# A change to a kernel

A Trainium2 kernel in raw Bass. Each change is traced through the code before it is run; then its result is given, and at the end why.

## The inputs

From the reference program:

~~~python
kernel_name = 'mk_xattn_seq_d2_seqx_r4_7a4cc7'
~~~

The reference program's inputs, by name, type and shape:

~~~text
x: float32 [2, 1024, 256]
ctx_768: float32 [2, 77, 192]
L0_xattn_wq1: float32 [256, 1024]
L0_xattn_wk1: float32 [256, 1024]
L0_xattn_wv1: float32 [256, 1024]
L0_xattn_wo1: float32 [1024, 256]
L0_xattn_bo1: float32 [256]
L0_xattn_wq2: float32 [256, 1024]
L0_xattn_wk2: float32 [192, 1024]
L0_xattn_wv2: float32 [192, 1024]
L0_xattn_wo2: float32 [1024, 256]
L0_xattn_bo2: float32 [256]
L0_xattn_w_ff1: float32 [256, 2048]
L0_xattn_b_ff1: float32 [2048]
L0_xattn_w_ff2: float32 [1024, 256]
L0_xattn_b_ff2: float32 [256]
L0_xattn_g1: float32 [256]
L0_xattn_b1: float32 [256]
L0_xattn_g2: float32 [256]
L0_xattn_b2: float32 [256]
L0_xattn_g3: float32 [256]
L0_xattn_b3: float32 [256]
L1_xattn_ln1_g: float32 [256]
L1_xattn_ln1_b: float32 [256]
L1_xattn_ln2_g: float32 [256]
L1_xattn_ln2_b: float32 [256]
L1_xattn_ln3_g: float32 [256]
L1_xattn_ln3_b: float32 [256]
L1_xattn_sa_wq: float32 [256, 1024]
L1_xattn_sa_wk: float32 [256, 1024]
L1_xattn_sa_wv: float32 [256, 1024]
L1_xattn_sa_wo: float32 [1024, 256]
L1_xattn_sa_bo: float32 [256]
L1_xattn_ca_wq: float32 [256, 1024]
L1_xattn_ca_wk: float32 [192, 1024]
L1_xattn_ca_wv: float32 [192, 1024]
L1_xattn_ca_wo: float32 [1024, 256]
L1_xattn_ca_bo: float32 [256]
L1_xattn_ff_w1: float32 [256, 2048]
L1_xattn_ff_b1: float32 [2048]
L1_xattn_ff_w2: float32 [1024, 256]
L1_xattn_ff_b2: float32 [256]
~~~

## The kernel

This version passes the check below. Parts that the changes do not touch are left out, as marked.

~~~python
import collections
from contextlib import ExitStack
import numpy as np
import concourse.bass as bass
from concourse import mybir
from concourse.alu_op_type import AluOpType as ALU
F32 = mybir.dt.float32
F16 = mybir.dt.float16
ACT = mybir.ActivationFunctionType
AX = mybir.AxisListType
P = 128
BATCH, TOKENS, DIM = 2, 1024, 256
# ... lines 13 to 19 left out
PAIRS = HEADS // 2
TILES = TOKENS // P
KC = DIM // P
BLK = 512
BLKS = TOKENS // BLK
# ... lines 25 to 30 left out
HALF = TILES // 2
KEY_STEPS = TILES // 2
# ... lines 33 to 35 left out
GROUPS = TILES // 2
# ... lines 37 to 41 left out
X_STEPS = X_TILES
X_ALL = BLKS * X_STEPS
X_RING, X_LAG = 4, 2
X_PARTS = [(i, h) for i in range(X_TILES) for h in range(X_HEADS)
           if h * CTX < i * X_STRIDE + X_ROWS and (h + 1) * CTX > i * X_STRIDE + (1 if i else 0)]
PEAK_GROUPS = [(0, 6), (6, 5), (11, 5)]
PEAKS_ROUND = 2 * (HALF * len(PEAK_GROUPS) + 1)
# ... lines 49 to 52 left out
def x_parts(j):
    half, i = divmod(j, X_TILES)
    out = []
    for n, (tile, h) in enumerate(X_PARTS):
        if tile == i:
            tiles = [t for t, other in X_PARTS if other == h]
            out.append((half * len(X_PARTS) + n, half * X_HEADS + h, tile == tiles[0], tile == tiles[-1]))
# ... lines 60 to 85 left out
X_LATER = [(HALF + t, g) for t in range(HALF) for g in range(len(PEAK_GROUPS))]
Step = collections.namedtuple("Step", "kind step par head ahead")
PEAK = ("max",)
HIGH = ("q", "k", "v", "merge", "ck", "cm", "cv")
def take(step):
    return Step("take", (step.kind, step.step), step.par, step.head, step.ahead)
# ... lines 92 to 97 left out
SCORE_RING, PEAK_RING, HIGH_RING = 2, 2, 1
MOVES = 12
def queries(par, ahead):
    return [Step("q", b, par, 0, ahead) for b in range(BLKS)]
def key_blocks(par, ahead):
    return [Step("k", b, par, 0, ahead) for b in range(BLKS)]
def values(par, ahead):
    return [Step("v", b, par, 0, ahead) for b in range(2)]
def maxima(par, head):
    first = [Step("arrive", 0, par, 0, 0)] if head == 0 else []
    tiles = [[Step("max", (t, h), par, head, 0) for h in range(BLKS)] for t in range(TILES)]
    tiles[0] = first + tiles[0]
    for half in range(2):
# ... lines 111 to 120 stand in the diff
    return [Step("polish" if s in polished(unit) else "refine", s, par, head, 0)]
def value(s, par, head):
    out = [Step("value", s, par, head, 0)]
    if s % KEY_STEPS == KEY_STEPS - 1:
        out.append(Step("gather", s // KEY_STEPS, par, head, 0))
    return out
def self_unit(pair, head):
    par, last, first = pair % 2, pair == PAIRS - 1, pair == 0
    nxt, behind = (((par, 1), (1 - par, 0)), ((1 - par, 0), (1 - par, 1)))[head]
    prv = (par, 0) if head == 1 else (1 - par, 1)
    before = head == 1 or not first
    after = (1 - head) if last else 2
    peaks_of = maxima(*nxt)[1:] if after else [[]] * (TILES - 1)
    peaks_of.append(maxima(*behind)[0] if after > 1 else [])
    second = SHIFT_STEPS[1]
    if first and head == 0:
        peaks_of, second = first_peaks(), HALF - 1
    placed = collections.defaultdict(list)
    if not last and head == 0:
        placed[0] = [Step("start", 0, 1 - par, 0, 1)]
        for at, step in zip((0, 1, 2, 4), queries(1 - par, 1) + key_blocks(1 - par, 1)):
            placed[at].append(step)
    elif not last:
        for at, step in zip((1, 3), values(1 - par, 1)):
            placed[at].append(step)
    if head == 1 and not first:
        for at, h in ((4, 0), (6, 1)):
            placed[at].append(Step("merge", h, 1 - par, 0, -1))
    if head == 0:
        placed[5].append(Step("ck", 0, par, 0, 0))
        placed[7].append(Step("cm", 0, par, 0, 0))
    else:
        placed[5].append(Step("cv", 0, par, 0, 0))
    loads = collections.defaultdict(list)
    if head == 0:
        if pair + 2 <= PAIRS:
            loads[1].append(Step("fetch", ("S", pair + 2), par, 0, 0))
        if pair < 6:
            loads[1].append(Step("split", ("W", pair), par, 0, 0))
        elif pair == 6:
            loads[3].append(Step("bias", 0, par, 0, 0))
        if pair == 1:
            loads[0].append(Step("reload", 0, par, 0, 0))
        loads[6].append(Step("fetch", ("C", pair + 1), par, 0, 0))
    else:
        if pair + 2 <= PAIRS:
            loads[3].append(Step("split", ("S", pair + 2), par, 0, 0))
        loads[7].append(Step("split", ("C", pair + 1), par, 0, 0))
        if pair < 5:
            loads[7].append(Step("fetch", ("W", pair + 1), par, 0, 0))
    out = [Step("unit", 0, par, head, 0)]
    for s in range(TILES):
        peaks = [step for step in peaks_of[s] if step.kind == "max"]
        if s == SHIFT_STEPS[0] and after:
            out.append(Step("shift", 0, *nxt, 0))
        elif s == second:
            out.append(Step("shift", 1, par, head, 0))
# ... lines 178 to 181 left out
        out.append(Step("score", s, par, head, 0))
# ... lines 183 to 189 left out
        if s >= LAG:
            out += value(s - LAG, par, head)
        elif before:
            out += value(TILES - LAG + s, *prv)
        if spread[2]:
            out += spread[2] + ends
    return out
def mark(name):
    return Step("mark", name, 0, 0, 0)
# ... lines 199 to 211 stand in the diff
    out += low(TILES - 1, par, 1, HEADS - 1) + taken([Step("merge", 0, par, 0, 0)]) + [mark("merge0")]
    for s in range(TILES - LAG, TILES):
        out += value(s, par, 1) + [mark(f"value{s}")]
    return out + taken([Step("merge", 1, par, 0, 0)])
STEPS = self_steps()
ALL = collections.Counter(s.kind for s in STEPS)
HIGHS = sum(ALL[k] for k in HIGH)
class Pace:
    def __init__(self, phase_round):
# ... lines 221 to 223 left out
    def walk(self, do, until=None):
        while self.next < len(STEPS):
            s = STEPS[self.next]
            self.next += 1
            if s.kind == "mark":
# ... lines 229 to 244 left out
    def tiles(self, step):
        return self.n("unit", times=TILES) + (step.step + 1 - self.back(step) * TILES)
    def shifts(self, step):
        return self.round * ALL["shift"] + 2 * self.here("unit") - (1 if step.step < KEY_STEPS else 0)
# ... lines 249 to 259 left out
def build(nc, io):
    ctx = ExitStack()
    with ctx:
# ... lines 263 to 355 left out
        first_loaded = [sem(f"first_loaded{p}") for p in range(GROUPS)]
# ... lines 357 to 375 left out
        norm_ready = sem("norm_ready")
        turned_full = sem("turned_full")
        turned_out = sem("turned_out")
        norm_split = sem("norm_split")
# ... lines 380 to 382 left out
        a = collections.namedtuple("Sems", names)(*[sem(f"self_{n}") for n in names.split()])
        xpeak_full = sem("xpeak_full")
        xpeak_free = sem("xpeak_free")
        xscores_full = sem("xscores_full")
# ... lines 387 to 409 left out
        def hold(eng, sem_, value):
            eng.wait_ge(sem_, value)
            eng.sem_inc(held, 1)
        @block.sync
        def _(sp):
# ... lines 415 to 437 left out
            def attention(g):
# ... lines 439 to 456 left out
                def do(step, pair):
# ... lines 458 to 471 left out
                    elif step.kind == "shift":
                        sp.wait_ge(a.shift_combined, pace.n("shift") + 1)
# ... lines 474 to 500 left out
            for g in range(ROUNDS):
# ... lines 502 to 504 left out
                for s, (block_, pair) in enumerate(X_MERGES[:X_LAID]):
                    sp.wait_ge(xlay_low, g * X_LAID + s + 1)
                    for part in range(2):
                        sp.dma_start_transpose(oT[part][:, pair, block_ * BLK:(block_ + 1) * BLK]
                                               .rearrange("p (t q) -> p t q", q=P),
                                               lay(s, part)).then_inc(xlaid[s % X_BUFFERS], 16)
# ... lines 511 to 521 left out
            for p in range(GROUPS):
                sp.wait_ge(y_free, (ROUNDS * 3 - 1) * TILES + 2 * (p + 1) + 2)
                tiles = slice(2 * p, 2 * (p + 1))
                sp.dma_start(io["out"][(ROUNDS - 1) % BATCH, 2 * p * P:2 * (p + 1) * P, :]
                             .rearrange("(t p) d -> p t d", p=P), x[:, tiles, :]).then_inc(x_stored, 16)
            sp.wait_ge(x_stored, (ROUNDS - 1 + GROUPS) * 16 + CREDIT)
        @block.gpsimd
        def _(pool):
# ... lines 530 to 571 left out
            def context_low():
                hold(pool, ctx_high, 2 * BATCH)
                for b in range(BATCH):
                    high, low = [t[:, :, :].rearrange("p c n -> p (c n)") for t in cT[b]]
                    last = pool.tensor_tensor(low, c32[:, 2 * b * CTX_COLS:2 * (b + 1) * CTX_COLS], high, ALU.subtract)
                last.then_inc(ctx_split, 1)
            splits = [1]
            def split(source, high, low, done):
                i = splits[0]
                splits[0] += 1
                e = i % 2
                hold(pool, raw_loaded[e], (i // 2 + 1) * 16)
                pool.tensor_scalar(high, source(e), W_SCALE, 1.0, ALU.mult, ALU.mult)
                pool.tensor_scalar(source(e), source(e), W_SCALE, 1.0, ALU.mult, ALU.mult)\
                    .then_inc(raw_scaled[e], 1)
                pool.wait_ge(raw_scaled[e], i // 2 + (1 if e else 0))
                pool.tensor_tensor(low, source(e), high, ALU.subtract).then_inc(raw_used[e], 1)
                pool.drain().then_inc(done, 1)
            def split_pair(kind):
                high, low = [wp[kind][:, part, :, :].rearrange("p s n -> p (s n)") for part in range(2)]
                split(lambda e: raw[e][:, 0:6 * P], high, low, self_split if kind == "S" else cross_split)
            def split_piece(n):
                at = n % 8
                high, low = [w[:, at * PIECE:(at + 1) * PIECE] for w in wide]
                split(lambda e: raw[e][:, :], high, low, piece_split)
            def norm(index, p):
                two = slice(2 * p, 2 * p + 2)
                pool.wait_ge(moments_ready, index * TILES + 2 * (p + 1))
                pool.tensor_tensor(var_eps[:, two], mean_var[:, two, 1], eps[:, :], ALU.add)\
                    .then_inc(var_ready, 1)
                pool.wait_ge(var_ready, index * GROUPS + (p + 1))
                pool.tensor_tensor(rstd[:, two], var_eps[:, two], minus_half[:, :], ALU.pow)\
                    .then_inc(rstd_ready, 1)
            def add_bias(index, row):
                if row:
                    pool.wait_ge(norm_ready, index * TILES + TILES)
                else:
                    hold(pool, rows_loaded, (index // (3 * BATCH) + 1) * 16)
                    pool.wait_ge(x_loaded, (index // 3 + 1) * 16)
                pool.tensor_tensor(x[:, :, :], x[:, :, :],
                                   rows[:, row, :].unsqueeze(1).to_broadcast([P, TILES, DIM]), ALU.add)\
                    .then_inc(bias_added, 1)
            def attention(g):
                pace = Pace(g)
                def do(step, pair):
                    if step.kind == "split":
                        kind, n = step.step
                        if kind == "W":
                            if g and n == 0:
                                hold(pool, y_full, g * (3 * TILES) - TILES)
                            elif g and n == 2:
                                hold(pool, up_full, g * (BLKS * FF_CHUNKS))
                            split_piece(n)
                        elif n < PAIRS or g + 1 < ROUNDS:
                            hold(pool, a.work_full, pace.n(*HIGH))
                            split_pair(kind)
                    elif step.kind == "bias":
                        add_bias(g * 3, 0)
                    elif step.kind == "polish":
                        slot = pace.slot(step)
                        pool.wait_ge(a.exp_done, pace.tiles(step) + SCORE_RING)
# ... lines 633 to 635 left out
            def cross(g):
                def polish(n):
                    slot = n % X_RING
                    pool.wait_ge(xexp_done, g * X_ALL + n + 1)
# ... lines 640 to 645 left out
                for n in range(X_ALL + X_LAG):
# ... lines 647 to 649 left out
                    if n < X_ALL and x_by_pool(n):
                        polish(n)
                    if n == 1:
                        add_bias(g * 3 + 1, 1)
                    elif n == 3:
                        hold(pool, y_full, g * (3 * TILES) + TILES)
                        split_piece(8)
                    elif n == 6:
                        split_piece(9)
            pool.sem_inc(bias_added, CREDIT)
            second_rows()
            for p in range(GROUPS):
                norm(0, p)
            constants()
            mask_rows()
            context_low()
            split_pair("C")
            for g in range(ROUNDS):
                attention(g)
                for p in range(GROUPS):
                    norm(g * 3 + 1, p)
# ... lines 671 to 683 stand in the diff
            pe.sem_inc(a.probs_used, RING)
            def three(out, left, right, first, last):
                pe.matmul(out, left[0], right[0], start=first, stop=False)
                pe.matmul(out, left[0], right[1], start=False, stop=False)
                return pe.matmul(out, left[1], right[0], start=False, stop=last)
            def attention(g):
                pace = Pace(g)
                b = g % BATCH
                def bank():
                    n = pace.here(*HIGH)
                    if n >= len(first_high):
                        pe.wait_ge(a.work_free, pace.n(*HIGH) + HIGH_RING)
                    elif n >= 4:
                        pe.wait_ge(a.work_free, pace.n(*HIGH) - 3 + HIGH_RING)
# ... lines 698 to 703 left out
                def weight(kind, c, column):
                    return [wp[kind][:, part, column + (c if column == 0 else 2 * c), :] for part in range(2)]
                def do(step, pair):
# ... lines 707 to 709 left out
                    elif step.kind in ("q", "k"):
                        if pace.here("start") == 1:
                            pe.wait_ge(norm_split, g * 3 * GROUPS + 2 * (s + 1))
                        out = bank()
                        for c in range(KC):
                            last = three(out[:, :], weight("S", c, 0 if step.kind == "q" else 2),
                                         [hT[part][:, c, s * BLK:(s + 1) * BLK] for part in range(2)],
                                         c == 0, c == KC - 1)
                        last.then_inc(a.work_full, 1)
                    elif step.kind == "v":
                        out = bank()
                        for i in range(4):
                            t = 4 * s + i
                            for c in range(KC):
                                last = three(out[:, i * P:(i + 1) * P],
                                             [hT[part][:, c, t * P:(t + 1) * P] for part in range(2)],
                                             weight("S", c, 3), c == 0, c == KC - 1)
                        last.then_inc(a.work_full, 1)
                    elif step.kind == "ck":
                        pe.wait_ge(cross_split, pace.n("ck") + 1)
                        out = bank()
                        for c in range(2):
                            last = three(out[:, 0:CTX], weight("C", c, 2),
                                         [cT[b][part][:, c, 0:CTX] for part in range(2)], c == 0, c == 1)
                        last.then_inc(a.work_full, 1)
                    elif step.kind == "cm":
                        out = bank()
                        for c in range(KC):
                            last = three(out[:, c * 2 * CTX:(c + 1) * 2 * CTX], weight("C", c, 0),
                                         [kd[part][:, :] for part in range(2)], True, True)
                        last.then_inc(a.work_full, 1)
                    elif step.kind == "cv":
                        out = bank()
                        for k, i in enumerate(sorted({i for i, h in X_PARTS if h // 2 == pair % HALF})):
                            cols = slice(x_offset(i), x_offset(i) + X_ROWS)
                            for c in range(2):
                                last = three(out[0:X_ROWS, k * P:(k + 1) * P],
                                             [cT[b][part][:, c, cols] for part in range(2)],
# ... lines 748 to 751 left out
                    elif step.kind == "max":
# ... lines 753 to 756 left out
                        first_query = t // HALF * BLK + t % HALF
                        pe.matmul(out[:, :], qa[par][head][:, first_query:first_query + (P - 1) * HALF + 1:HALF],
                                  ka[par][head][:, h * BLK:(h + 1) * BLK], start=True, stop=True)\
                            .then_inc(a.peak_full, 1)
                    elif step.kind == "score":
                        if pace.here("score") == 0:
                            pe.wait_ge(a.work_free, g * HIGHS + len(first_high) + HIGH_RING)
# ... lines 764 to 780 left out
                    elif step.kind == "value":
                        slot = pace.here("value") % RING
                        pe.wait_ge(a.polished if pace.polished(step) else a.refined, pace.lows(step))
                        first = s % KEY_STEPS == 0
                        if first:
                            pe.wait_ge(a.outs_free, pace.n("gather") + 1)
                        for i, k in enumerate([2 * (s % KEY_STEPS) + i for i in range(2)]):
                            v = vals[par][:, k, head, :]
                            for t in range(HALF):
# ... lines 790 to 807 left out
            def project(index, t, w, turned=None, last_merge=None, beside=None):
                out = y_bank(index, t)
                pe.wait_ge(y_free, index * TILES + (t + 1))
                for c in range(PAIRS):
                    if turned is not None and c >= PAIRS - X_TURNED:
                        pe.wait_ge(xmerge_free, turned + c - (PAIRS - X_TURNED) + 1)
                    if last_merge is not None and c == PAIRS - 1:
                        pe.wait_ge(a.work_free, last_merge)
# ... lines 816 to 822 left out
            def turn(index, p):
                pe.wait_ge(norm_ready, index * TILES + 2 * (p + 1))
                if index or p >= 2:
                    pe.wait_ge(turned_out, index * GROUPS + (p - 1))
                for c in range(KC):
                    for i in range(2):
                        last = pe.transpose(turn_bank(index, p)[:, (2 * c + i) * P:(2 * c + i + 1) * P],
                                            xn[:, (2 * p + i) % 4, c * P:(c + 1) * P], ident[:, :])
                last.then_inc(turned_full, 1)
            def cross(g, walk):
# ... lines 833 to 847 left out
                def peak(t, group):
                    h0, n = PEAK_GROUPS[group]
                    if group == 0 and t % 2 == 0:
                        pe.wait_ge(turned_out, (index + 1) * GROUPS + t // 2 + 1)
# ... lines 852 to 856 left out
                def shift(block_):
# ... lines 858 to 866 left out
                def score(n, beside):
# ... lines 868 to 871 left out
                    if n >= 2:
                        pe.wait_ge(xexp_done, g * X_ALL + n - 1)
                    if d == 0:
                        pe.wait_ge(norm_split, (index + 1) * GROUPS + 2 * (block_ + 1))
# ... lines 876 to 892 left out
                    last.then_inc(xscores_full, 1)
                def value(n):
# ... lines 895 to 898 left out
                    if n == 0:
                        pe.wait_ge(turned_out, (index + 2) * GROUPS)
                    for i in range(2):
                        for part, head, starts, ends in x_parts(2 * d + i):
# ... lines 903 to 906 left out
                            v = xv[0:X_ROWS, part, :]
                            for t in range(HALF):
# ... lines 909 to 921 left out
                def merge(block_, pair):
# ... lines 923 to 925 left out
                    for t in range(HALF):
# ... lines 927 to 929 left out
                first, second = (g + 1) * HIGHS - 1 + HIGH_RING, (g + 1) * HIGHS + HIGH_RING
# ... lines 931 to 934 left out
                project(index, 0, 0, last_merge=first)
# ... lines 936 to 941 left out
                turn(index + 1, 0)
                project(index, 4, 0, last_merge=second)
                turn(index + 1, 1)
# ... lines 945 to 950 left out
                turn(index + 1, 2)
                for t in range(2, HALF):
# ... lines 953 to 955 left out
                for n in range(X_ALL):
                    beside = {}
                    if n == 0:
                        beside[1] = shift, (0,)
                    elif n == X_LATER_STEPS + 1:
                        beside[0] = shift, (1,)
                    if n == 1:
                        turn(index + 1, 3)
                    for k in X_LATER_AT.get(n, ()):
                        beside[k] = peak, next(later)
                    score(n, beside)
                    if n >= X_LAG:
                        value(n - X_LAG)
                value(X_ALL - 2)
                pe.wait_ge(piece_split, g * PIECES + 8)
                pe.wait_ge(xexp_done, g * X_ALL + X_ALL - 1)
                for buffer in range(X_BUFFERS):
                    hold(pe, xlaid[buffer], x_laid(g, buffer, PAIRS))
                project(index + 1, 0, 0)
                value(X_ALL - 1)
# ... lines 976 to 981 left out
                for buffer in range(X_BUFFERS):
                    hold(pe, xlaid[buffer], x_laid(g, buffer))
                project(index + 1, 4, 0, turned=g * X_TURNED)
                turn(index + 2, 0)
                project(index + 1, 5, 0)
                turn(index + 2, 1)
                project(index + 1, 6, 0)
                project(index + 1, 7, 0)
            def feed_forward(g, ahead):
# ... lines 991 to 993 left out
                for n in range(BLKS * FF_CHUNKS):
                    s, m = divmod(n, FF_CHUNKS)
                    if m == 0:
                        pe.wait_ge(norm_split, index * GROUPS + 2 * (s + 1))
                    if n == 1:
                        pe.wait_ge(y_free, index * TILES + 2)
                    pe.wait_ge(inner_ready, base + (n + 1))
                    for half in (1, 0):
                        out = four[2 * ((n + 1) % 2) + half]
                        for c in range(KC):
                            at = (2 + 2 * c + half) * PIECE + m * P
                            last = three(out, [wide[part][:, at:at + P] for part in range(2)],
                                         [hT[part][:, c, s * BLK:(s + 1) * BLK] for part in range(2)],
                                         c == 0, c == KC - 1)
# ... lines 1008 to 1015 stand in the diff
                        ahead("k0")
                        turn(index + 1, 2)
# ... lines 1018 to 1033 stand in the diff
                            ahead(name)
            pe.wait_ge(consts_ready, 4)
            for p in range(GROUPS):
                turn(0, p)
            walk = attention(0)
            walk("shift")
            pe.wait_ge(consts_ready, 10 + 2 * len(X_PARTS))
            pe.wait_ge(ones_ready, 2)
            hold(pe, ctx_split, 1)
            for g in range(ROUNDS):
# ... lines 1044 to 1047 left out
        def _(act):
            act.sem_inc(a.exp_done, SCORE_RING)
            def attention(g):
# ... lines 1051 to 1054 left out
                def do(step, pair):
# ... lines 1056 to 1087 left out
                    elif step.kind == "cv":
                        out = bank()
                        mine = [(n, i, h) for n, (i, h) in enumerate(X_PARTS) if h // 2 == pair % HALF]
                        for n, i, h in mine:
                            at = (i - mine[0][1]) * P + h % 2 * DH
                            last = act.activation(xv[0:X_ROWS, pair // HALF * len(X_PARTS) + n, DH:2 * DH],
# ... lines 1094 to 1105 left out
            def norm(index, p, chunks=range(KC)):
                k, l = index % 3, index // (3 * BATCH)
                if 0 in chunks:
                    act.wait_ge(turned_full, index * GROUPS + (p + 1))
                    if index or p >= 2:
                        act.wait_ge(norm_split, index * GROUPS + (p - 1))
                for c in chunks:
                    source = turn_bank(index, p)[:, 2 * c * P:2 * (c + 1) * P]
                    gain = params[:, l, 2 * k * KC + c:2 * k * KC + c + 1]
                    bias = params[:, l, (2 * k + 1) * KC + c:(2 * k + 1) * KC + c + 1]
                    act.activation(hT[0][:, c, 2 * p * P:2 * (p + 1) * P], source, ACT.Identity,
                                   bias=bias, scale=gain)
                    last = act.activation(t32[:, p % 2, c, :], source, ACT.Identity,
                                          bias=bias, scale=gain)
                if KC - 1 in chunks:
                    last.then_inc(turned_out, 1)
            def cross(g):
                done = [g * X_TURNED]
                def merge(block_, pair):
                    s = block_ * PAIRS + pair
                    if s < X_LAID:
                        act.wait_ge(xouts_free, g * BLKS * HEADS + 2 * (s + 1))
                        if x_laid(g, s % X_BUFFERS, s):
                            hold(act, xlaid[s % X_BUFFERS], x_laid(g, s % X_BUFFERS, s))
# ... lines 1130 to 1135 left out
                def exponential(n):
                    act.wait_ge(xscores_full, g * X_ALL + n + 1)
# ... lines 1138 to 1147 left out
                for n in range(X_ALL + X_LAG + 1):
                    for m in x_merges(n):
                        merge(*m)
                    if n < X_ALL:
                        exponential(n)
            def feed_forward(g, ahead):
# ... lines 1154 to 1160 left out
                for n in range(BLKS * FF_CHUNKS):
# ... lines 1162 to 1164 left out
                    act.activation(gelu32[:, n % 2, :], four[2 * ((n + 1) % 2) + 1], ACT.Gelu, scale=W_BACK,
                                   bias=params[:, l, 6 * KC + FF_CHUNKS + m:6 * KC + FF_CHUNKS + m + 1])\
                       .then_inc(gelu_ready, 1)
                    if n < 2:
                        norm(index, n + 2)
                    if n:
                        high(n - 1)
                    if ahead and 8 <= n < 12:
                        norm(index + 1, (n - 8) // 2, [n % 2])
                    elif ahead and n == 13:
# ... lines 1175 to 1183 stand in the diff
            hold(act, raw_loaded[0], 16)
            act.activation(wp["S"][:, 0, :, :].rearrange("p s n -> p (s n)"), raw[0][:, 0:6 * P],
                           ACT.Copy, scale=W_SCALE).then_inc(first_weights, 1)
            act.wait_ge(params_loaded, 16)
            for p in range(GROUPS):
                norm(0, p)
            walk = attention(0)
            walk("k0")
            hold(act, ctx_loaded, 16)
            for b in range(BATCH):
                for part in range(2):
# ... lines 1195 to 1201 stand in the diff
            act.wait_ge(consts_ready, 10 + 2 * len(X_PARTS))
            hold(act, ctx_split, 1)
            for g in range(ROUNDS):
                walk()
                for p in range(GROUPS):
                    norm(g * 3 + 1, p)
                cross(g)
                for p in range(2):
                    norm(g * 3 + 2, p)
                walk = attention(g + 1) if g + 1 < ROUNDS else None
                feed_forward(g, walk)
        @block.vector
        def _(dve):
# ... lines 1215 to 1223 left out
            dve.sem_inc(a.work_free, HIGH_RING)
            dve.sem_inc(a.outs_free, 1)
            def attention(g):
# ... lines 1227 to 1230 left out
                def do(step, pair):
# ... lines 1232 to 1239 left out
                    if kind in ("q", "k"):
                        parts = staged["qk".index(kind)]
                        cols = slice(s * BLK, (s + 1) * BLK)
                        dve.scalar_tensor_tensor(out=parts[1][:, cols], in0=out[:, :],
                                                 scalar=Q_BACK if kind == "q" else W_BACK,
                                                 in1=parts[0][:, cols], op0=ALU.mult, op1=ALU.subtract)\
                           .then_inc(a.work_free, 1)
                    elif kind == "v":
                        v = vals[par][:, :, :, :].rearrange("p t h w -> p (t h) w")[:, 8 * s:8 * (s + 1), :]
                        dve.scalar_tensor_tensor(out=v[:, :, 0:DH],
                                                 in0=out[:, :].rearrange("p (n d) -> p n d", d=DH),
                                                 scalar=W_BACK, in1=v[:, :, DH:2 * DH],
                                                 op0=ALU.mult, op1=ALU.subtract).then_inc(a.work_free, 1)
                    elif kind == "merge":
                        upper, lower = [oT[i][:, pair, s * BLK:(s + 1) * BLK] for i in range(2)]
                        dve.tensor_tensor(lower, out[:, :], upper, ALU.subtract).then_inc(a.work_free, 1)
                    elif kind == "ck":
                        for h in range(2):
                            mine, cols = slice(h * DH, (h + 1) * DH), slice(h * CTX, (h + 1) * CTX)
                            last = dve.scalar_tensor_tensor(out=kd[1][mine, cols], in0=out[mine, 0:CTX],
                                                            scalar=W_BACK, in1=kd[0][mine, cols],
                                                            op0=ALU.mult, op1=ALU.subtract)
                        last.then_inc(a.work_free, 1)
                    elif kind == "cm":
                        upper, lower = [m[:, :, pair * 2 * CTX:(pair + 1) * 2 * CTX] for m in m_all]
                        dve.scalar_tensor_tensor(out=lower,
                                                 in0=out[:, 0:4 * CTX].rearrange("p (c n) -> p c n", c=KC),
                                                 scalar=W_BACK, in1=upper, op0=ALU.mult, op1=ALU.subtract)\
                           .then_inc(a.work_free, 1)
                    elif kind == "cv":
                        mine = [(n, i, h) for n, (i, h) in enumerate(X_PARTS) if h // 2 == pair % HALF]
                        for n, i, h in mine:
                            at = (i - mine[0][1]) * P + h % 2 * DH
                            v = xv[0:X_ROWS, pair // HALF * len(X_PARTS) + n, :]
                            last = dve.scalar_tensor_tensor(out=v[:, 0:DH], in0=out[0:X_ROWS, at:at + DH],
                                                            scalar=mask[0:X_ROWS, n:n + 1], in1=v[:, DH:2 * DH],
                                                            op0=ALU.mult, op1=ALU.subtract)
                        last.then_inc(a.work_free, 1)
# ... lines 1278 to 1284 left out
                    elif step.kind == "combine":
                        dve.wait_ge(a.peak_free, pace.n(*PEAK) + PEAK_RING)
                        dve.wait_ge(a.row_ready, pace.n("combine", times=16) + CREDIT)
                        dve.tensor_reduce(shift16[s][:, :], minima[:, s * HALF:(s + 1) * HALF, :],
                                          AX.X, ALU.min)\
                           .then_inc(a.shift_combined, 1)
                    elif step.kind == "refine":
                        slot = pace.slot(step)
                        dve.wait_ge(a.exp_done, pace.tiles(step) + SCORE_RING)
                        dve.tensor_tensor(prob[1][:, slot, :], prob32[:, slot, :],
                                          prob[0][:, slot, :], ALU.subtract).then_inc(a.refined, 1)
                    elif step.kind == "gather":
                        dve.wait_ge(a.probs_used, pace.n("value") + RING)
                        view = self_outs[:, 0:HALF * OUT_W].rearrange("p (t w) -> p t w", w=OUT_W)
                        inverse = inv[:, s * HALF:(s + 1) * HALF]
                        dve.reciprocal(inverse, view[:, :, DH]).then_inc(a.inverse_ready, 1)
                        dve.wait_ge(a.inverse_ready, pace.n("gather") + 1)
                        dve.tensor_tensor(o_nat[:, par, s * HALF:(s + 1) * HALF, head * DH:(head + 1) * DH],
                                          view[:, :, 0:DH], inverse.unsqueeze(2).to_broadcast([P, HALF, DH]),
# ... lines 1304 to 1312 left out
            def normalise(index, p):
                source = x if index % 3 else x_next
                dve.wait_ge(rstd_ready, index * GROUPS + (p + 1))
                if index or p >= 2:
                    dve.wait_ge(turned_full, index * GROUPS + (p - 1))
                for t in (2 * p, 2 * p + 1):
                    dve.tensor_scalar(xn[:, t % 4, :], source[:, t, :], mean_var[:, t, 0:1], rstd[:, t:t + 1],
                                      ALU.subtract, ALU.mult).then_inc(norm_ready, 1)
            def split(index, p):
                dve.wait_ge(turned_out, index * GROUPS + (p + 1))
                cols = slice(2 * p * P, 2 * (p + 1) * P)
                dve.tensor_tensor(hT[1][:, :, cols], t32[:, p % 2, :, :], hT[0][:, :, cols], ALU.subtract)\
                   .then_inc(norm_split, 1)
# ... lines 1326 to 1332 left out
            def cross(g, walk):
# ... lines 1334 to 1343 left out
                def shift(block_):
# ... lines 1345 to 1352 left out
                def refine(n):
                    slot = n % X_RING
                    dve.wait_ge(xexp_done, g * X_ALL + n + 1)
                    dve.tensor_tensor(prob[1][0:X_ROWS, slot, :], prob32[0:X_ROWS, slot, :],
                                      prob[0][0:X_ROWS, slot, :], ALU.subtract).then_inc(xrefined, 1)
                def gather(n):
                    block_, d = divmod(n, X_STEPS)
                    for h in x_ended(d):
                        seq = block_ * HEADS + h
                        dve.wait_ge(xheads_full, g * BLKS * HEADS + seq + 1)
                        view = x_outs[seq % len(x_outs)][:, 0:HALF * OUT_W].rearrange("p (t w) -> p t w", w=OUT_W)
                        inverse = inv[:, h % 2 * HALF:(h % 2 + 1) * HALF]
# ... lines 1365 to 1369 left out
                        at = (s // 2 % 2) * HALF
                        dve.tensor_tensor(o_nat[:, s % 2, at:at + HALF, h % 2 * DH:(h % 2 + 1) * DH],
                                          view[:, :, 0:DH], inverse.unsqueeze(2).to_broadcast([P, HALF, DH]),
# ... lines 1373 to 1391 left out
                split(index + 1, 0)
                take_y(index, 5)
                moments_of(index + 1, 2)
                split(index + 1, 1)
# ... lines 1396 to 1402 left out
                for t in range(2, HALF):
# ... lines 1404 to 1406 left out
                shift(0)
                split(index + 1, 2)
                later = iter(X_LATER)
                for n in range(X_ALL):
                    for at in X_LATER_AT.get(n, ()):
                        if n == 2 and at == 0:
                            split(index + 1, 3)
                        peak(*next(later))
                    if n == X_LATER_STEPS + 1:
                        shift(1)
# ... lines 1417 to 1420 left out
                refine(X_ALL - 1)
                gather(X_ALL - 2)
                dve.wait_ge(bias_added, index + (2 + CREDIT))
                take_y(index + 1, 0)
                gather(X_ALL - 1)
# ... lines 1426 to 1433 left out
                for buffer in range(2):
                    hold(dve, xlaid[buffer], x_laid(g, buffer))
# ... lines 1436 to 1438 left out
                split(index + 2, 0)
                take_y(index + 1, 5)
                moments_of(index + 2, 2)
                split(index + 2, 1)
# ... lines 1443 to 1447 left out
            def feed_forward(g, ahead):
# ... lines 1449 to 1458 left out
                                             in1=oT[0][:, m, cols], op0=ALU.mult, op1=ALU.subtract)\
                       .then_inc(inner_low, 1)
                for n in range(BLKS * FF_CHUNKS):
                    m = n % FF_CHUNKS
                    dve.wait_ge(gelu_ready, base + (n + 1))
                    if n >= 2:
                        dve.wait_ge(inner_low, base + (n - 1))
                    dve.scalar_tensor_tensor(out=inner32[:, n % 2, :], in0=four[2 * ((n + 1) % 2)],
                                             scalar=bias_a[:, m:m + 1], in1=gelu32[:, n % 2, :],
# ... lines 1468 to 1473 stand in the diff
                        if n == 2:
                            hold(dve, next_loaded, (g + 1) * 16)
                        moments(index + 1, n - 2)
# ... lines 1477 to 1496 stand in the diff
                            ahead(name)
            for p in range(2):
                hold(dve, first_loaded[p], 16)
                moments(0, p)
            normalise(0, 0)
            normalise(0, 1)
            for p in range(2, GROUPS):
                hold(dve, first_loaded[p], 16)
                moments(0, p)
            dve.wait_ge(first_weights, 1)
            high, low = [wp["S"][:, part, :, :].rearrange("p s n -> p (s n)") for part in range(2)]
# ... lines 1508 to 1511 left out
            split(0, 0)
            normalise(0, 3)
            for p in range(1, GROUPS):
                split(0, p)
            hold(dve, params_loaded, 16)
            walk = attention(0)
            walk("shift")
# ... lines 1519 to 1568 left out
~~~

## The check

Each version is built for the chip and then run in the instruction-level simulator with its race detector on. The run must end, and the outputs must be finite and agree with the reference within bounds. A version can fail by a data race, a semaphore race, a deadlock, NaN or inf, wrong values, a read of memory that it has not written, or a refusal by the build. The simulator fills memory that was never written with NaN and refuses most reads of bytes that still belong to an earlier tile. The race detector takes semaphore waits and drains, with what follows from them, as order. Queue order serves between TensorE's matmuls and transposes, except in the row-tile case below; on another engine it does not order a compute instruction's write after an earlier compute instruction's read, whatever the distance. It also counts as data races, when nothing orders them, two engines on one PSUM bank and 32-partition quadrant, reads included; two matmuls from different row tiles of one tiling mode into one bank and quadrant; and two Pool instructions in which different Q7 cores both read or both write the same 16 partitions, the cores being counted from each operand's start partition. A wait on an engine's compute instruction covers its earlier compute instructions. Most reads of SBUF or PSUM bytes last written under another tensor's name are refused, padding included.

## Change 1, to the kernel above

~~~diff
--- before.py
+++ after.py
@@ -111,10 +111,13 @@
         last = (half + 1) * HALF - 1
         tiles[last] = tiles[last] + [Step("combine", half, par, head, 0)]
     return tiles
+AHEAD_TILES = 6
+MAXIMA_OF = {4: range(0, 2), 5: range(2, 4), 6: range(4, 5), 7: range(5, 6)}
+MAXIMA_BY = {4: "max1", 5: "max3", 6: "max4", 7: "max5"}
 def first_peaks():
     own, other = maxima(0, 0), maxima(0, 1)
-    return [own[4] + own[5], own[6] + own[7], other[0] + other[1], other[2] + other[3], other[4], other[5],
-            other[6] + other[7], maxima(1, 0)[0]]
+    return [own[6] + own[7], other[0], other[1] + other[2], other[3], other[4], other[5] + other[6],
+            other[7], maxima(1, 0)[0]]
 def polished(unit):
     return POLISHED[unit % 2] if unit else FIRST_POLISHED
 def low(s, par, head, unit):
@@ -199,13 +202,14 @@
 def self_steps():
     q, k, v = queries(0, 0), key_blocks(0, 0), values(0, 0)
     out = [Step("start", 0, 0, 0, 0)]
-    for name, part in (("q0", q[:1]), ("k0", k[:1]), ("q1 k1", q[1:] + k[1:]), ("v0", v[:1])):
+    for name, part in (("q0", q[:1]), ("k0", k[:1]), ("v0", v[:1]), ("q1 k1", q[1:] + k[1:])):
         out += taken(part) + [mark(name)]
     out += taken(v[1:]) + [Step("split", ("S", 1), 0, 0, 0), mark("v1")]
-    for n, tile in enumerate(maxima(0, 0)[:HALF]):
+    for n, tile in enumerate(maxima(0, 0)[:AHEAD_TILES]):
         at = 1 + max(i for i, step in enumerate(tile) if step.kind == "max" and step.step[1] == 0)
         out += tile[:at] + [mark(f"max{n} first")] + tile[at:] + [mark(f"max{n}")]
-    out += [Step("shift", 0, 0, 0, 0), mark("shift")]
+        if n == HALF - 1:
+            out += [Step("shift", 0, 0, 0, 0), mark("shift")]
     for pair in range(PAIRS):
         out += self_unit(pair, 0) + self_unit(pair, 1)
     par = (PAIRS - 1) % 2
@@ -671,13 +675,15 @@
                 cross(g)
                 for p in range(GROUPS):
                     norm(g * 3 + 2, p)
-                add_bias(g * 3 + 2, 2)
+                hold(pool, xscores_full, (g + 1) * X_ALL)
+                hold(pool, norm_split, (g * 3 + 3) * GROUPS)
+                split_piece(6)
                 if g + 1 < ROUNDS:
                     for p in range(GROUPS):
                         norm(g * 3 + 3, p)
-                hold(pool, xscores_full, (g + 1) * X_ALL)
-                split_piece(6)
+                    hold(pool, norm_ready, (g * 3 + 3) * TILES + HALF)
                 split_piece(7)
+                add_bias(g * 3 + 2, 2)
         @block.tensor
         def _(pe):
             pe.sem_inc(a.scores_full, CREDIT)
@@ -1008,8 +1014,8 @@
                     last.then_inc(up_full, 1)
                     if n < 2:
                         turn(index, n + 2)
-                    elif ahead and n in (8, 9):
-                        turn(index + 1, n - 8)
+                    elif ahead and n in (8, 10):
+                        turn(index + 1, n // 2 - 4)
                     elif ahead and n == 13:
                         ahead("q0")
                     elif ahead and n == 14:
@@ -1018,16 +1024,18 @@
                     elif ahead and n == 15:
                         turn(index + 1, 3)
                 pe.wait_ge(piece_split, (g + 1) * PIECES)
-                marks = {1: ["q1 k1"], 2: ["v0"], 3: ["v1"], 6: ["shift"]}
+                marks = {0: ["v0"], 1: ["q1 k1"], 3: ["v1"], 5: ["shift"]}
                 for t in range(TILES):
                     if t == 0:
                         pe.wait_ge(inner_ready, base + BLKS * FF_CHUNKS + 1)
                     if t % HALF == 0:
                         pe.wait_ge(inner_low, base + (t // HALF + 1) * FF_CHUNKS)
                     beside = {}
-                    if ahead and t in (4, 5):
-                        names = [f"max{2 * (t - 4) + i}{end}" for i in range(2) for end in (" first", "")]
-                        beside = {c: (lambda name=name: ahead(name)) for c, name in zip((0, 2, 4, 6), names)}
+                    if ahead and t >= HALF:
+                        tiles = range(MAXIMA_OF[t].start, MAXIMA_OF[t].stop)
+                        names = [f"max{i}{end}" for i in tiles for end in (" first", "")]
+                        places = (0, 2, 4, 6) if len(tiles) == 2 else (2, 5)
+                        beside = {c: (lambda name=name: ahead(name)) for c, name in zip(places, names)}
                     project(index, t, 6, beside=beside)
                     if ahead:
                         for name in marks.get(t, []):
@@ -1175,9 +1183,10 @@
                         ahead("q0")
                     elif ahead and n == 14:
                         ahead("k0")
+                if ahead:
+                    norm(index + 1, 2)
                 high(BLKS * FF_CHUNKS - 1)
                 if ahead:
-                    norm(index + 1, 2)
                     norm(index + 1, 3)
             act.wait_ge(consts_ready, 3)
             act.activation(inv[:, 0:2], eps[:, :], ACT.Exp)
@@ -1195,7 +1204,7 @@
                     cols = slice((2 * b + part) * CTX_COLS, (2 * b + part + 1) * CTX_COLS)
                     act.activation(cT[b][0][:, part, :], c32[:, cols], ACT.Copy).then_inc(ctx_high, 1)
             walk("q1 k1")
-            act.wait_ge(a.work_free, 4 + HIGH_RING)
+            act.wait_ge(a.work_free, 5 + HIGH_RING)
             for dest, source in moves("k", 0, 0):
                 act.dma_start(dest, source).then_inc(a.head0_ready, 16)
             walk("v1")
@@ -1468,6 +1477,8 @@
                                              op0=ALU.add, op1=ALU.mult).then_inc(inner_ready, 1)
                     if n < 2:
                         split(index, n + 2)
+                    elif ahead and n in (11, 12):
+                        split(index + 1, n - 11)
                     if n:
                         low(n - 1)
                     if ahead and 2 <= n < 6:
@@ -1477,20 +1488,20 @@
                     elif ahead and n in (6, 7):
                         normalise(index + 1, n - 6)
                     elif ahead and n in (11, 12):
-                        split(index + 1, n - 11)
                         normalise(index + 1, n - 9)
                     elif ahead and n == 14:
                         ahead("q0")
                     elif ahead and n == 15:
                         ahead("k0")
+                        split(index + 1, 2)
                 low(BLKS * FF_CHUNKS - 1)
                 dve.wait_ge(bias_added, index + (1 + CREDIT))
-                marks = {1: ["q1 k1"], 2: ["v0"], 3: ["v1"], 6: ["shift"]}
+                marks = {1: ["v0", "q1 k1"], 3: ["v1"], 5: ["shift"]}
                 for t in range(TILES):
-                    if ahead and t < 2:
-                        split(index + 1, t + 2)
-                    if ahead and t in (4, 5):
-                        ahead(f"max{2 * (t - 4) + 1}")
+                    if ahead and t == 0:
+                        split(index + 1, 3)
+                    if ahead and t >= HALF:
+                        ahead(MAXIMA_BY[t])
                     take_y(index, t)
                     if ahead:
                         for name in marks.get(t, []):
~~~

### Trace

1. Hunks in order.
- `first_peaks`, `AHEAD_TILES`, `MAXIMA_OF`, `MAXIMA_BY`: six own maximum tiles run before the first unit instead of four.
- `self_steps`: the high order becomes q0, k0, v0, q1, k1, v1. The `shift` step stays after tile 3, and tiles 4 and 5 follow it.
- Pool tail: `split_piece(6)` runs before the next norms, two holds are added, and `add_bias(g * 3 + 2, 2)` comes last.
- PE: turn(index+1, 1) moves from n=9 to n=10. Marks and maxima places change.
- ACT: `norm(index + 1, 2)` runs before `high(15)`. The k-move wait rises from 4 to 5.
- DVE: splits 0 and 1 precede `low(n - 1)`, split 2 goes to n=15, split 3 to t=0. Marks change.

2. Is every maximum issued once, in the same order? Old: own 0..3 ahead, then own 4..7, other 0..7, maxima(1,0)[0]. New: own 0..5 ahead, then own 6+7, other 0, 1+2, 3, 4, 5+6, 7, maxima(1,0)[0]. Both lists have eight entries and the sequence is identical, so the peak ring and `minima` see the same order. Other tile 3, which carries combine 0, stays at s=3. Other tile 7 stays at s=6. Own combine 1 moves from s=1 to s=0, ahead of `second = HALF - 1` = 3. The shift inputs are never later than before.

3. Tiles 4 and 5 now follow `shift` 0. Could that shift's delivery touch what they read? `first_query = t // HALF * BLK + t % HALF` gives 512 and 513 with stride 4, so both read query block 1. Shift 0 belongs to block 0. The old list also issued own 4 onward after that shift, so this ordering pair is not new.

4. Mark walk in the last phase.
- PE t=4: `MAXIMA_OF[4]` = 0,1, giving four names at places 0,2,4,6.
- PE t=5: tiles 2,3 likewise, then `shift` after the project. The mark `shift` follows mark `max3`.
- PE t=6: `max4 first` at c=2 and `max4` at c=5. PE t=7: `max5`.
- The lambda binds `name=name`.
- DVE: max1, max3, `shift` after take_y(5), max4, max5, each before `take_y(t)`. No name is walked out of step order.

Combine 0's `row_ready` wait still covers only the rows of earlier combines. Tiles 4 and 5 contain no combine, which sits at `last = (half + 1) * HALF - 1`.

5. High order. `a.work_free` counts positions. k1 is now position 4 (q0 0, k0 1, v0 2, q1 3, k1 4), so ACT's k moves need five frees. `act.wait_ge(a.work_free, 5 + HIGH_RING)` asks for exactly that. On PE, position 4 waits `pace.n - 3 + HIGH_RING`, so position 0 is free; position 5 waits for position 1. In the overlapped tail DVE frees q0 at n=14 and k0 at n=15, before PE's k1 (t=1) and v1 (t=3).

6. Does v0 read finished hT? It reads token tiles 0..3, groups 0 and 1. q0, earlier on PE, waited `norm_split, g * 3 * GROUPS + 2`. v1 reads tiles 4..7 and follows q1, whose wait is for 4. The data are ready in both cases.

7. Is v0's PSUM bank free? Position 2 used to be q1, whose wait for norm_split +4 also implied that all four turned banks had been read. v0 has no such wait: `elif step.kind == "v": out = bank()`. In round 0 PE can reach v0 while ACT still reads turn bank 3. In later rounds v0 comes after project t=0, when the `four` banks of n=15 may still be read. If `first_high[2]` were a turn bank or one of those, this would be a conflict. The bank choice and any further wait are in left-out lines 698 to 703 and in the definition of `first_high`. This cannot be decided from print and remains the main doubt.

8. FF loop, n=8..15, with index+1 groups.
- PE n=8 turns group 0. ACT n=8,9 norms it and raises turned_out +1.
- PE n=10 turns group 1, needing norm_ready +4 (DVE n=6,7). ACT n=10 waits for it. PE n=10 waits on an earlier `inner_ready` and, for the turn, on norm_ready +4, neither of which involves ACT's norm at n=10.
- DVE n=11: split 0 needs turned_out +1 (ACT n=9). normalise 2 needs turned_full +1.
- DVE n=12: `gelu_ready` 13 already lies behind ACT's n=11 norm, so split 1 gets its +2. normalise 3 needs turned_full +2 from PE n=10.
- PE n=13: q0 has norm_split +2. PE n=14: k0, then turn 2 with norm_ready +6 and turned_out +1.

No cycle appears.

9. End of the loop. DVE n=15 runs split 2, needing turned_out +3 from ACT's norm 2. That norm now precedes `high(15)`, and needs turned_full +3 (PE n=14) and norm_split +1. Under the old placement, norm 2 waited behind `high(15)`. `high(15)` needs DVE's `inner_ready` of n=15, which is raised before split 2. No loop forms. Split 3 at t=0 needs norm 3 after `high(15)`. PE's turn 3 at n=15 needs turned_out +2 and norm_ready +8, both available.

10. Does the earlier norm 2 overwrite hT that FF still reads? Group 2 is columns 512..767, read by PE at n=8..15 with s=1. ACT has already taken gelu(15), whose source needs PE's n=15 `up_full`, incremented once after both halves. The wait itself is in left-out lines 1162 to 1164, but gelu's `four` read needs it. DVE's split 2 writes `hT[1]` after gelu_ready 16. The t32 slot 0 was read by split 0, which norm 2 waits for through norm_split +1.

11. Pool. `split_piece(6)` waits for all of this round's xscores, so PE's earlier down projection, which used pieces 6 and 7, is past. The new hold `norm_split, (g * 3 + 3) * GROUPS` is met by `split(index, 3)` at DVE n=1. That split depends on ACT and PE, not on piece 6: the up matmuls use pieces 2..5 (`2 + 2 * c + half`). The next norms need moments at DVE n=2..5. The hold `(g * 3 + 3) * TILES + HALF` is met after normalise 0 and 1 at n=6,7, whose rstd came from those norms just before it. Then come piece 7 and the bias. PE waits for piece 7 only after n=15, and DVE waits for `bias_added` only after `low(15)`. The last round skips norms and hold together.

12. Bias moved late: who touches `x`? `add_bias(index, 2)` still waits `norm_ready` index*TILES+8, so all reads by normalise are done. The next round's normalise reads `x_next`. `take_y` waits `bias_added, index + (1 + CREDIT)`, and the count per round is unchanged. The piece order 8, 9, 6, 7 is also unchanged, so the `splits` counter and raw slots keep parity. `rstd` rewriting is ordered through moments_ready, raised by DVE after its earlier normalise.

13. Weighing. Every printed wait, recounted, closes without a cycle, and the one constant tied to high order was raised to match. The riskiest new access is v0's PSUM write at position 2. Its data are covered by q0's norm_split wait, but its bank is settled only in unseen lines. If the version fails, a PSUM bank race there is likeliest. The forecast is a pass.

Verdict before the run: it passes the check (chance of passing: 66 in 100).

### Result

The version passed the check. It also gave the right result on a Trainium2 chip.

## Why change 1 passed

A near version failed with a data race:

~~~text
RaceCondition: Single-core race (core 0)
WRITE(hT0) without proper synchronization with prior op READ(hT0) which is PE instruction #6109, but this WRITE is only synchronized with PE instructions through #6100.
Prior Instruction I-10252 :  PE Matmult out=[dt.float32@scores0_set:[[1024, 128], [1, 512]]] in=[dt.float16@hT0_set+512:[[2048, 128], [1, 512]], dt.float16@wide1_set+2944:[[8608, 128], [1, 128]]] start_tensor_calc=False stop_tensor_calc=False tile_size=(128, 128) tile_position=(0, 0) 
[cut]
~~~

From that version to this one:

~~~diff
--- before.py
+++ after.py
@@ -203,5 +203,5 @@
     q, k, v = queries(0, 0), key_blocks(0, 0), values(0, 0)
     out = [Step("start", 0, 0, 0, 0)]
-    for name, part in (("q0", q[:1]), ("k0", k[:1]), ("q1 k1", q[1:] + k[1:]), ("v0", v[:1])):
+    for name, part in (("q0", q[:1]), ("k0", k[:1]), ("v0", v[:1]), ("q1 k1", q[1:] + k[1:])):
         out += taken(part) + [mark(name)]
     out += taken(v[1:]) + [Step("split", ("S", 1), 0, 0, 0), mark("v1")]
@@ -1025,5 +1025,5 @@
                         turn(index + 1, 3)
                 pe.wait_ge(piece_split, (g + 1) * PIECES)
-                marks = {1: ["q1 k1"], 2: ["v0"], 3: ["v1"], 5: ["shift"]}
+                marks = {0: ["v0"], 1: ["q1 k1"], 3: ["v1"], 5: ["shift"]}
                 for t in range(TILES):
                     if t == 0:
@@ -1184,8 +1184,9 @@
                     elif ahead and n == 14:
                         ahead("k0")
-                        norm(index + 1, 2)
+                if ahead:
+                    norm(index + 1, 2)
+                high(BLKS * FF_CHUNKS - 1)
                 if ahead:
                     norm(index + 1, 3)
-                high(BLKS * FF_CHUNKS - 1)
             act.wait_ge(consts_ready, 3)
             act.activation(inv[:, 0:2], eps[:, :], ACT.Exp)
@@ -1204,5 +1205,5 @@
                     act.activation(cT[b][0][:, part, :], c32[:, cols], ACT.Copy).then_inc(ctx_high, 1)
             walk("q1 k1")
-            act.wait_ge(a.work_free, 4 + HIGH_RING)
+            act.wait_ge(a.work_free, 5 + HIGH_RING)
             for dest, source in moves("k", 0, 0):
                 act.dma_start(dest, source).then_inc(a.head0_ready, 16)
@@ -1496,5 +1497,5 @@
                 low(BLKS * FF_CHUNKS - 1)
                 dve.wait_ge(bias_added, index + (1 + CREDIT))
-                marks = {1: ["q1 k1"], 2: ["v0"], 3: ["v1"], 5: ["shift"]}
+                marks = {1: ["v0", "q1 k1"], 3: ["v1"], 5: ["shift"]}
                 for t in range(TILES):
                     if ahead and t == 0:
~~~

The tightest place is ACT's early `norm(index + 1, 2)`. It writes `hT[0]` columns 512 to 767, and the up matmuls with s = 1 (n = 8 to 15) still read those columns.

In this version the call stands after the loop, so ACT has already run the gelu of n = 15. That gelu reads a `four` bank which PE fills before `last.then_inc(up_full, 1)`. The increment covers PE's earlier reads of `hT`. ACT's own wait line is not printed, but the pass agrees with it.

The near version issued `norm(index + 1, 2)` inside the n = 14 branch. The message names a write of hT0 against PE #6109, a matmul reading `hT0_set+512`, with order only through #6100. `norm` waits for `turned_full` from `turn(index + 1, 2)`, which PE issues at the end of n = 14. In n = 15, six matmuls of `half` 1 and three of `half` 0 follow, so the ninth would be #6109 and that turn's last would be #6100. This count is inferred from the loops. The deciding rule is the checker's, stated in its message: the write must be ordered after the read.

The v0 reordering differs too, but the message does not touch it.

The trace in hindsight. The forecast was right. Step 10 decided it: it found columns 512..767 read "by PE at n=8..15 with s=1" and closed the write through gelu(15). It rested on ACT's left-out wait.

The recounts of `norm_split`, `turned_out`, `turned_full` and `norm_ready` in steps 8, 9 and 11 agree with the code.

Step 7 rested on left-out bank lines and stayed open. The pass settles that v0 causes no conflict the checker sees, though the reason stays unprinted. Step 13 ranked that bank above the `hT` write, which is where the near version broke.

To carry over. When a write into a buffer shared by two phases is moved earlier across a software-pipelined loop, find the last iteration that reads those columns and check that a wait covering that iteration, not only the producer's handshake, comes before the write.
